# A change to a kernel

A Trainium2 kernel in Tile. Each change is traced through the code before it is run; then its result is given, and at the end why.

## The inputs

From the reference program:

~~~python
kernel_name = 'mk_adj_preln_d4_adj_512_9f3484'
~~~

The reference program's inputs, by name, type and shape:

~~~text
x: float32 [3327, 512]
adj: int32 [3327, 3327]
L0_gnn_W: float32 [8, 512, 64]
L0_gnn_a1: float32 [8, 64]
L0_gnn_a2: float32 [8, 64]
L1_gnn_W: float32 [512, 512]
L1_gnn_a_l: float32 [4, 128]
L1_gnn_a_r: float32 [4, 128]
L2_gnn_W: float32 [512, 512]
L2_gnn_a: float32 [1, 8, 128]
L3_gnn_W_self: float32 [512, 512]
L3_gnn_b_self: float32 [512]
L3_gnn_W_nb: float32 [512, 512]
L3_gnn_b_nb: float32 [512]
L3_gnn_W_comb: float32 [1024, 512]
L3_gnn_b_comb: float32 [512]
~~~

## The kernel

This version passes the check below. Parts that the changes do not touch are left out, as marked.

~~~python
from contextlib import ExitStack
import concourse.bass as bass
import concourse.tile as tile
from concourse import mybir
from concourse.masks import make_identity
from concourse._compat import with_exitstack
F32 = mybir.dt.float32
BF16 = mybir.dt.bfloat16
I32 = mybir.dt.int32
U32 = mybir.dt.uint32
FP8 = mybir.dt.float8e4
F32R = mybir.dt.float32r
AF = mybir.ActivationFunctionType
ALU = mybir.AluOpType
AX = mybir.AxisListType
PSUM = bass.MemoryType.PSUM
DRAM = bass.MemoryType.DRAM
P = 128
EPS = 1e-5
SLOPE = 0.2
S_MIN = 1e-35
BIG = 2.0 ** 30
S2_MAX = 30.0
S_CLIP = 40.0
GP_ON_DVE = [(5, 12, 19), tuple(range(18, 26)), (4, 9, 14, 19, 24)]
KIND = "bssvv"
@with_exitstack
def tile_gnn(ctx: ExitStack, tc: tile.TileContext, x, adj, W0, a01, W1, al, ar, W2, a2,
             Ws, bs, Wn, bn, Wc, bc, out):
    nc = tc.nc
    N, D = x.shape
    NT = (N + P - 1) // P
    KC = D // P
    main = ctx.enter_context(ExitStack())
    def pn(t):
        return min(P, N - t * P)
    PER = 4
    chunks = [(t, min(PER, NT - t)) for t in range(0, NT, PER)]
    where = {t0 + k: (c, k) for c, (t0, n) in enumerate(chunks) for k in range(n)}
    JG = [(0, 6), (6, 6), (12, 6), (18, 4), (22, 4)]
    JM = max(n for _, n in JG)
    jwhere = {j0 + i: (g, i) for g, (j0, n) in enumerate(JG) for i in range(n)}
    heads = [8, 4, 8]
    WMAX = PER * P
    const = main.enter_context(tc.tile_pool(name="const", bufs=1))
    dram = main.enter_context(tc.tile_pool(name="scratch", bufs=1, space=DRAM))
    ps = main.enter_context(tc.tile_pool(name="ps", bufs=2, space=PSUM))
    accs = main.enter_context(tc.tile_pool(name="accs", bufs=4, space=PSUM))
    ident = const.tile([P, P], F32, name="ident")
    make_identity(nc, ident)
    identb = const.tile([P, P], BF16, name="identb")
    nc.vector.tensor_copy(identb, ident)
    negI = const.tile([P, P], F32, name="negI")
    nc.vector.tensor_scalar(negI, ident, -1.0, None, op0=ALU.mult)
    ones_row = const.tile([16, P], F32, name="ones_row")
    nc.vector.memset(ones_row, 1.0)
    neghalf = const.tile([P, 1], F32, name="neghalf")
    nc.vector.memset(neghalf, -0.5)
    deg2 = const.tile([P, NT], F32, name="deg2")
    nc.vector.memset(deg2, 2.0)
    rdeg2 = const.tile([P, NT], F32, name="rdeg2")
    bias = const.tile([P, D], F32, name="bias")
    dg1 = const.tile([P, NT, P], FP8, name="dg1")
    flagf = const.tile([1, 1], F32, name="flagf")
    nc.vector.memset(flagf, 0.0)
    A_BUFS = [8, 6, 8]
    xs = [x] + [[dram.tile([n * P, D], F32, name=f"x{l}_{c}") for c, (_, n) in enumerate(chunks)]
                for l in range(1, 4)]
    maskd = [[dram.tile([P, nt, nj, P], FP8, name=f"mask_{c}_{g}") for g, (_, nj) in enumerate(JG)]
             for c, (_, nt) in enumerate(chunks)]
    s1d = [dram.tile([H, NT * P], F32, name=f"s1_{l}") for l, H in enumerate(heads)]
    def dims(l):
        H = heads[l]
        DA = D // H + 1
        AO = -(-(3 * DA + 1) // 8) * 8 if l != 1 else 3 * DA + 1
        return H, DA, AO, 2 * AO
    abd = []
    for l in range(3):
        H, DA, AO, HW = dims(l)
        if l == 1:
            abd.append([dram.tile([H, 2, P, nj, AO], BF16, name=f"ab{l}_{g}") if KIND[g] == "b" else
                        dram.tile([H, 2, P, nj, 2 * DA], F32, name=f"ab{l}_{g}") for g, (_, nj) in enumerate(JG)])
        else:
            abd.append([dram.tile([H, P, nj, HW], BF16, name=f"ab{l}_{g}") for g, (_, nj) in enumerate(JG)])
    y1d = [dram.tile([n * P, D], F32, name=f"y1_{c}") for c, (_, n) in enumerate(chunks)]
    y2d = [dram.tile([P, nj, 2, D], F32, name=f"y2_{g}") for g, (_, nj) in enumerate(JG)]
    Xd = [dram.tile([D, D], F32, name=f"X{i}") for i in range(2)]
    def x_rows(l, t):
        if l == 0:
            return x[t * P:t * P + pn(t), :]
        c, k = where[t]
        return xs[l][c][k * P:k * P + pn(t), :]
    mk = main.enter_context(tc.tile_pool(name="mk", bufs=6))
    work = main.enter_context(ExitStack())
    pre = work.enter_context(tc.tile_pool(name="pre", bufs=2))
    def transposed(src, pool, name, bufs=2, behind=None):
        tp = ps.tile([P, KC, P], F32, name="tp", bufs=2)
        for k in range(KC):
            tr = nc.tensor.transpose(tp[:, k, :], src[:, k * P:(k + 1) * P], ident)
            if k == 0 and behind:
                after(tr, behind)
        dst = pool.tile([P, KC, P], F32, name=name, bufs=bufs)
        nc.scalar.copy(dst, tp)
        return dst
    def after(inst, name):
        tc.add_manual_dep(inst.ins, name, mybir.DependencyInfo(mybir.DependencyClass.NoSync,
                                                               mybir.DependencyReason.SCHED_ONLY))
    stored = {}
    gone = []
    stats = []
    WW = D // 2 + 8
    def load_comb(i):
        wc = pre.tile([P, KC, 2 * WW], F32, name="w")
        wc = wc[:, :, :D]
        ld = nc.sync.dma_start(wc, Wc[i * D:(i + 1) * D, :].rearrange("(c p) o -> p c o", p=P))
        after(ld, stored["gate"])
        return wc
    class Fusion:
        def __init__(self, i, wc):
            self.i, self.wc, self.w = i, wc, {}
            self.w_src, self.b_src = ((Ws, bs), (Wn, bn))[i]
        def load(self, k, behind):
            self.w[k] = pre.tile([P, D], F32, name="xt")
            after(nc.gpsimd.dma_start(self.w[k], self.w_src[k * P:(k + 1) * P, :]), behind)
        def block(self, k, behind):
            w = self.w.pop(k)
            wT = transposed(w, pre, "hT", 2, behind)
            pw = ps.tile([P, D], F32, name="mm")
            for m in range(KC):
                nc.tensor.matmul(pw, wT[:, m, :], self.wc[:, m, :], start=(m == 0), stop=(m == KC - 1))
            nc.scalar.copy(w, pw)
            nc.gpsimd.dma_start(Xd[self.i][k * P:(k + 1) * P, :], w)
        def load_biases(self):
            if self.i == 0:
                after(nc.gpsimd.dma_start(bias, bc.partition_broadcast(P)), stored["gate"])
            self.b = pre.tile([P, KC], F32, name="bv", bufs=1)
            with nc.allow_non_contiguous_dma(reason="512 values"):
                after(nc.gpsimd.dma_start(self.b, self.b_src.rearrange("(c p) -> p c", p=P)), stored["gate"])
        def biases(self, behind):
            pb = ps.tile([P, D], F32, name="mm")
            for m in range(KC):
                mm = nc.tensor.matmul(pb, self.b[:, m:m + 1].to_broadcast([P, P]), self.wc[:, m, :],
                                      start=(m == 0), stop=(m == KC - 1))
                if m == 0:
                    after(mm, behind)
            nc.vector.tensor_add(bias, bias, pb)
    def load_mask(pool, t, g):
        hooks.done += 1
        n = pn(t)
        c, k = where[t]
        j0, nj = JG[g]
        w = min(nj * P, N - j0 * P)
        at = pool.tile([P, JM * P], BF16, name="at", bufs=3)
        if n < P:
# ... lines 155 to 160 left out
        tp = ps.tile([P, 8, P], BF16, name="tp", bufs=2)
        for j in range(nj):
            tr = nc.tensor.transpose(tp[:, j, :], at[:, j * P:(j + 1) * P], identb)
            if j == 0 and gone:
                after(tr, gone[-1])
        st = pool.tile([P, JM, P], FP8, name="st", bufs=3)
        nc.vector.tensor_scalar(st[:, :nj], tp[:, :nj], 0.0, 2.0, op0=ALU.is_gt, op1=ALU.mult, saturate=False)
        if j0 <= t < j0 + nj:
            d = pool.tile([P, P], BF16, name="d", bufs=1)
# ... lines 170 to 172 left out
    def mask_tiles(c, self_loops=False, early=False):
        t0, nt = chunks[c]
        tiles = []
        for g, (j0, nj) in enumerate(JG):
            m = mk.tile([P, PER * JM * P], FP8, name="m")
            v = m[:, :nt * nj * P].rearrange("p (k j i) -> p k j i", k=nt, j=nj)
            ld = nc.sync.dma_start(v, maskd[c][g])
            if early and c == 0:
                after(ld, stored[21])
            if self_loops:
# ... lines 183 to 189 left out
    DH = D // 8
    a_srcs = [a01, (al, ar), (a2[0, :, :DH], a2[0, :, DH:])]
    def open_layer(l):
        L = Layer()
        L.l = l
        L.to_store = []
        if l == 3:
            L.w = []
            for i in range(2):
                w = pre.tile([P, KC, 2 * WW], F32, name="w")[:, :, :D]
# ... lines 200 to 202 left out
        H = heads[l]
        DK = D // H
        H2 = H // 2
        w = pre.tile([P, KC, 2 * WW], F32, name="w")[:, :, :2 * (D // 2 + H)]
        L.w = w.rearrange("p c (f o) -> p c f o", f=2)
        av = []
        for i in range(2):
            av.append(pre.tile([P, 2, H2, DK], F32, name="h"))
# ... lines 211 to 213 left out
        for k in range(KC):
            for f in range(2):
# ... lines 216 to 219 left out
                else:
                    W = (W1, W2)[l - 1]
# ... lines 222 to 224 left out
        for i in range(2):
            for k in range(KC):
                pr = pre.tile([P, 2, H2, DK], F32, name="e" if l or i else "AB", bufs=1)
                (nc.gpsimd if l == 0 and i else nc.vector).tensor_mul(pr, L.w[:, k, :, :D // 2].rearrange("p f (g o) -> p f g o", g=H2), av[i])
                nc.vector.tensor_reduce(L.w[:, k, :, D // 2 + i * H2:D // 2 + (i + 1) * H2], pr, AX.X, ALU.add)
        L.ks2 = pre.tile([P, NT, H], F32, name="ks2")
        L.ns2 = pre.tile([P, NT, H], F32, name="ns2")
        L.s12 = pre.tile([P, NT, 2, H], F32, name="s12", bufs=1)
        nc.vector.memset(L.s12, 0.0)
        return L
    def norm(xt, pool):
        st = pre.tile([P, 6], F32, name="st")
        nc.vector.bn_stats(st, xt)
        mv = pre.tile([P, 4], F32, name="mv")
        stats.append(nc.vector.bn_aggr(mv[:, 0:2], st).ins.name)
        nc.gpsimd.tensor_scalar(mv[:, 2:3], mv[:, 1:2], EPS, None, op0=ALU.add)
        nc.gpsimd.tensor_tensor(mv[:, 2:3], mv[:, 2:3], neghalf, ALU.pow)
        nc.gpsimd.tensor_scalar(mv[:, 3:4], mv[:, 0:1], mv[:, 2:3], -1.0, op0=ALU.mult, op1=ALU.mult)
        h = pool.tile([P, D], F32, name="h", bufs=2)
        nc.scalar.activation(h, xt, AF.Relu, bias=mv[:, 3:4], scale=mv[:, 2:3])
        return h
    def high(v):
        b = v.bitcast(BF16)
        names = "abcd"[:len(v.shape) - 1]
        return b.rearrange(f"p {' '.join(names[:-1])} ({names[-1]} two) -> p {' '.join(names)} two", two=2)[..., 1]
    def pieces(L, t, AB, pool, first):
        l = L.l
        g, jj = jwhere[t]
        H, DA, AO, HW = dims(l)
        o, two = (t % 2, 2) if first else (0, 1)
        if o == 0:
            L.pt = pool.tile([P, H, 2, two, AO] if l == 1 else [P, H, two, HW], BF16, name="pt", bufs=3 if first else 2)
# ... lines 257 to 259 left out
        def dst(s, a):
            if l == 1:
                return pt[:, :, a, o, s * DA:(s + 1) * DA]
            return pt[:, :, o, a * AO + s * DA:a * AO + (s + 1) * DA]
        r = pool.tile([P, 2, H, DA], F32, name="r", bufs=2 if first else 1)
# ... lines 265 to 271 left out
        js = slice(jj + 1 - two, jj + 1)
        if o == two - 1 and l == 1:
            for a in range(2):
                L.to_store.append((abd[l][g][:, a, :, js, :].rearrange("h p j w -> p h j w"), pt[:, :, a]))
        elif first and o == two - 1:
            stored[t] = nc.sync.dma_start(abd[l][g][:, :, js, :].rearrange("h p j w -> p h j w"), pt).ins.name
        elif o == two - 1:
            L.to_store.append((abd[l][g][:, :, js, :].rearrange("h p j w -> p h j w"), pt))
    def project(L, t, hT, pool, first):
# ... lines 281 to 283 left out
        H, DA, AO, HW = dims(l)
        DK, H2 = DA - 1, H // 2
        pws = []
        for f in range(2):
            pw = (accs if first else ps).tile([P, D // 2 + H], F32, name="acc" if first else "mm")
            for k in range(KC):
                L.mm = nc.tensor.matmul(pw, hT[:, k, :], L.w[:, k, f, :], start=(k == 0), stop=(k == KC - 1)).ins.name
            nc.vector.tensor_scalar(L.s12[:n, t, :, f * H2:(f + 1) * H2],
                                    pw[:n, D // 2:].rearrange("p (i h) -> p i h", i=2), -S_CLIP, S_CLIP,
                                    op0=ALU.max, op1=ALU.min)
            pws.append(pw)
        s2 = L.s12[:, t, 1, :]
        AB = pool.tile([P, 2, H, DA], F32, name="AB", bufs=2 if first else 1)
# ... lines 297 to 303 left out
        if l == 1 and KIND[g] != "b":
            for f in range(2):
                hs = slice(f * H2, (f + 1) * H2)
                pt = pool.tile([P, H2, 2, 2, DA], F32R, name="pt", bufs=2)
# ... lines 308 to 318 left out
    def project_last(L, t, hT, i, behind=None):
# ... lines 320 to 322 left out
        pw = ps.tile([P, D], F32, name="mm")
        for k in range(KC):
            mm = nc.tensor.matmul(pw, hT[:, k, :], L.w[i][:, k, :], start=(k == 0), stop=(k == KC - 1))
            if k == 0 and behind:
                after(mm, behind)
        L.mm = mm.ins.name
        if i == 0:
            def add():
                y = pre.tile([P, D], F32, name="AB", bufs=1)
                sm = nc.vector.tensor_add(y, pw, bias)
                if behind:
                    after(sm, stats[-chunks[-1][1]])
                nc.sync.dma_start(y1d[c][kk * P:kk * P + n, :], y[:n])
            if behind:
                return add
            add()
        else:
            pt = pre.tile([P, 2, D], F32R, name="pt")
# ... lines 341 to 343 left out
    def send_s1(L, t, pool, first):
        H = heads[L.l]
        tps = ps.tile([H, P], F32, name="mm" if first else "tp", bufs=2)
        nc.tensor.transpose(tps, L.s12[:, t, 0, :], ident)
        s1t = pool.tile([8, P], F32, name="s1t", bufs=2)
        nc.scalar.copy(s1t[:H], tps)
        (nc.sync if first else nc.gpsimd).dma_start(s1d[L.l][:, t * P:(t + 1) * P], s1t[:H])
    def node_stages(L, t, get_x, pool, first=False):
        q = {}
        late = L.l == 3 and t >= NT - 4
        def s0():
            q["h"] = norm(get_x(), pool)
        def s1():
            behind = (L.mm if t == NT - 1 and not first else gone[-1]) if gone else None
            q["hT"] = transposed(q["h"], mp, "A", A_BUFS[2], behind) if late else transposed(q["h"], pool, "hT", 2, behind)
        def s2():
            if L.l == 3:
                project_last(L, t, q["hT"], 1)
            else:
                project(L, t, q["hT"], pool, first)
        def s3():
            if L.l != 3:
                for to, pt in L.to_store:
                    nc.sync.dma_start(to, pt)
                L.to_store = []
                send_s1(L, t, pool, first)
            elif late:
                left.append(lambda: project_last(L, t, q["hT"], 0, gone[-1]))
            else:
                project_last(L, t, q["hT"], 0)
        return [s0, s1, s2, s3] if first else [s0, lambda: None, s1, s2, s3]
    def close_terms(L):
        l = L.l
        H = heads[l]
        s2v = L.s12[:, :, 1, :].rearrange("p t h -> p h t")
        ex = pre.tile([P, 2 * H], F32, name="ex", bufs=1)
        nc.vector.tensor_reduce(ex[:, :H], s2v, AX.X, ALU.max)
        nc.vector.tensor_reduce(ex[:, H:], s2v, AX.X, ALU.min)
        nc.vector.tensor_scalar(ex[:, H:], ex[:, H:], -1.0, None, op0=ALU.mult)
        tp = ps.tile([2 * H, P], F32, name="tp", bufs=2)
        nc.tensor.transpose(tp, ex, ident)
        m = pre.tile([16, 1], F32, name="mx", bufs=1)
        nc.vector.tensor_reduce(m[:2 * H], tp, AX.X, ALU.max)
        dgm = pre.tile([16, 16], F32, name="dgm", bufs=1)
        nc.vector.tensor_scalar(dgm[:2 * H, :2 * H], ident[:2 * H, :2 * H], m[:2 * H], None, op0=ALU.mult)
        pM = ps.tile([P, 2 * H], F32, name="mm")
        nc.tensor.matmul(pM, ones_row[:2 * H, :], dgm[:2 * H, :2 * H], start=True, stop=True)
        M = pre.tile([P, 2 * H], F32, name="M", bufs=1)
        nc.vector.tensor_copy(M, pM)
        fl = pre.tile([1, 1], F32, name="fl", bufs=1)
# ... lines 394 to 396 left out
        L.c = pre.tile([P, NT, 2, H], F32, name="cpm")
        Mb = M[:, None, :H].to_broadcast([P, NT, H])
        s1v = L.s12[:, :, 0, :]
        uv = pre.tile([P, D], F32, name="e", bufs=1)
# ... lines 401 to 403 left out
        nc.vector.tensor_sub(L.c[:, :, 0, :], v, u)
        nc.vector.scalar_tensor_tensor(L.c[:, :, 0, :], Mb, -1.0, L.c[:, :, 0, :], op0=ALU.mult, op1=ALU.min)
        nc.vector.tensor_add(v, v, Mb)
        nc.vector.tensor_max(v, v, u)
        nc.vector.tensor_scalar(L.c[:, :, 1, :], v, -1.0, None, op0=ALU.mult)
        nc.scalar.activation(L.c, L.c, AF.Exp)
    class Hooks:
        def __init__(self):
            self.masks, self.tiles, self.flying, self.done = [], [], [], 0
        def run(self, every, n, masks=1):
            for st in list(self.flying):
                st.pop(0)()
                if not st:
                    self.flying.remove(st)
            if self.tiles and n % every == 0:
                st = self.tiles.pop(0)
                st.pop(0)()
                self.flying.append(st)
            for _ in range(masks):
                if self.masks:
                    self.masks.pop(0)()
        def drain(self):
            while self.tiles or self.flying:
                self.run(1, 0, 0)
    def real(a, g, ks, th):
        nj = JG[g][1]
        k0, k1 = ks[0], ks[-1] + 1
        t = mp.tile([P, 2, JM, P], F32R, name="t6", bufs=4)
        (nc.scalar.copy if KIND[g] == "s" else nc.vector.tensor_copy)(t[:, :k1 - k0, :nj], th[a][g][:, k0:k1])
        return t
    ahead = {}
    def load_pieces(L, pool, g, h):
        nj = JG[g][1]
        HW = dims(L.l)[3]
        tl = pool.tile([P, JM * HW], BF16, name="ab", bufs=7)
        v = tl[:, :nj * HW].rearrange("p (j w) -> p j w", j=nj)
        return v, nc.sync.dma_start(v, abd[L.l][g][h])
    def attention(L, hooks, open_next, close):
        l = L.l
        H, DA, AO, HW = dims(l)
        DK = DA - 1
        masks = mask_tiles(0, l == 1, l == 0)
        for c, (t0, nt) in enumerate(chunks):
            W = nt * P
            last = c + 1 == len(chunks)
            A = [mp.tile([P, D], F32, name="A", bufs=A_BUFS[l]) for _ in range(nt)]
            hook = 0
            for h in range(H):
                if last and h == H - 1:
                    for k in range(nt):
                        x_last[t0 + k] = load_x(l, t0 + k, mp, "A", A_BUFS[l], behind=gone[-1])
                    fusion = close()
                    if fusion:
                        fusion.load_biases()
                        fusion.load(0, gone[-1])
                        fusion.load(1, gone[-1])
                s1b = rp.tile([P, WMAX], F32, name="s1b", bufs=2)
                nc.sync.dma_start(s1b[:, :W], s1d[l][h, t0 * P:t0 * P + W].partition_broadcast(P))
                ab = []
                for a in range(2 if l == 1 else 1):
                    row = []
                    for g, (_, nj) in enumerate(JG):
                        if l == 1:
                            tl = mp.tile([P, JM * 2 * DA], F32R, name="ab", bufs=7)
                            two = KIND[g] != "b"
                            w = 2 * DA if two else AO
                            v = (tl if two else tl.bitcast(BF16))[:, :nj * w].rearrange("p (j w) -> p j w", j=nj)
                            ld = nc.sync.dma_start(v.bitcast(F32) if two else v, abd[l][g][h, a])
                        else:
                            v, ld = ahead.pop(g) if g in ahead else load_pieces(L, mp if l else bp, g, h)
                        row.append(v)
                    ab.append(row)
                if c == 0 and h == 1:
                    stored["gate"] = ld.ins.name
                    N_ = open_next()
                s1v = s1b[:, :W].rearrange("p (k i) -> p k i", k=nt)
                th, flip = [[], []], []
                for g, (j0, nj) in enumerate(JG):
                    pt = mp.tile([P, PER * JM * P], FP8, name="tht", bufs=11 if l == 1 else 7)
                    gt = pt if l == 1 else mp.tile([P, PER * JM * P], FP8, name="gt", bufs=7)
                    gv = gt[:, :nt * nj * P].rearrange("p (k j i) -> p k j i", k=nt, j=nj)
                    pv = pt[:, :nt * nj * P].rearrange("p (k j i) -> p k j i", k=nt, j=nj)
                    for jj in range(nj):
                        j = j0 + jj
                        if j in GP_ON_DVE[l]:
                            nc.vector.tensor_scalar(gv[:, :, jj, :], s1v, L.ns2[:, j, h:h + 1], 2.0,
                                                    op0=ALU.is_gt, op1=ALU.mult, saturate=False)
                        else:
                            nc.scalar.activation(gv[:, :, jj, :], s1v, AF.Relu, bias=L.ks2[:, j, h:h + 1], scale=BIG,
                                                 saturate=False)
                    flat = "p k j i -> p (k j i)"
                    mu = masks[g].rearrange(flat).bitcast(U32)
                    gu = gt[:, :nt * nj * P].bitcast(U32)
                    pu = pt[:, :nt * nj * P].bitcast(U32)
                    nc.vector.tensor_tensor(pu, gu, mu, ALU.bitwise_and)
                    if l == 1:
                        flip.append((pu, mu))
                    else:
                        nc.vector.tensor_tensor(gu, pu, mu, ALU.bitwise_xor)
                    th[0].append(pv)
                    th[1].append(gv)
                R = mp.tile([P, PER, 2, DA], F32, name="R", bufs=1)
                deg = l == 0 and h == 0
                for a in range(2 if l == 1 else 1):
                    passes = [(range(k0, min(nt, k0 + 2)), range(NT)) for k0 in range(0, nt, 2)]
                    if c == 0 and h == 0 and a == 0:
                        cut = JG[-1][0]
                        passes = [(ks, range(0, cut)) for ks, _ in passes] + [(ks, range(cut, NT)) for ks, _ in passes]
                    acc = {}
                    for ks, js in passes:
                        thr = {}
                        for j in js:
                            g, jj = jwhere[j]
                            if l == 1 and KIND[g] != "b" and g not in thr:
                                thr[g] = real(a, g, ks, th)
                            for k in ks:
                                if j == 0:
                                    acc[k] = accs.tile([P, 512], F32, name="acc")
                                if g in thr:
                                    mm = nc.tensor.matmul(acc[k][:, :2 * DA], thr[g][:, k - ks[0], jj, :], ab[a][g][:, jj, :],
                                                     start=(j == 0), stop=(j == NT - 1), skip_group_check=True)
                                elif l == 1:
                                    mm = nc.tensor.matmul(acc[k][:, :3 * DA], th[a][g][:, k, jj, :], ab[a][g][:, jj, :3 * DA],
                                                     start=(j == 0), stop=(j == NT - 1), skip_group_check=True)
                                else:
                                    o = 1 if deg else 0
                                    nc.tensor.matmul(acc[k][:, :3 * DA + o], th[0][g][:, k, jj, :],
                                                     ab[0][g][:, jj, :3 * DA + o], start=(j == 0), stop=False,
                                                     skip_group_check=True)
                                    mm = nc.tensor.matmul(acc[k][:, AO:AO + 3 * DA + o], th[1][g][:, k, jj, :],
                                                     ab[0][g][:, jj, AO:AO + 3 * DA + o], start=False, stop=(j == NT - 1),
                                                     skip_group_check=True)
                            if j == JG[3][0]:
                                late = mm.ins.name
                        if l == 2 and last and h == H - 1:
                            load_y2(yp, 0, late)
                        if js[-1] != NT - 1:
                            continue
                        for k in ks:
                            if l == 1:
                                nc.vector.tensor_reduce(R[:, k, a, :], acc[k][:, :3 * DA].rearrange("p (s d) -> p d s", s=3),
                                                        AX.X, ALU.add)
                            else:
                                v = acc[k][:, :2 * AO].rearrange("p (a w) -> p a w", a=2)[:, :, :3 * DA]
                                nc.vector.tensor_reduce(R[:, k], v.rearrange("p a (s d) -> p a d s", s=3), AX.X, ALU.add)
                            if deg:
                                n = pn(t0 + k)
                                nc.vector.tensor_reduce(deg2[:n, t0 + k:t0 + k + 1],
                                                        acc[k][:n, 3 * DA:AO + 3 * DA + 1:AO], AX.X, ALU.add)
                        gone.append(mm.ins.name)
                        hooks.run(1 if last else 3, hook, 2 if hook % 2 and c == 0 or hook % 3 == 0 and c else 1)
                        hook += 1
                    if a == 0:
                        for pu, mu in flip:
                            nc.vector.tensor_tensor(pu, pu, mu, ALU.bitwise_xor)
                if c == 0 and h == 0:
                    close_terms(L)
                Rv = R[:, :nt]
                nc.vector.tensor_mul(Rv, Rv, L.c[:, t0:t0 + nt, :, h:h + 1].to_broadcast([P, nt, 2, DA]))
                num = R[:, :, 0, :]
                nc.vector.tensor_add(num[:, :nt], Rv[:, :, 0, :], Rv[:, :, 1, :])
                rc = mp.tile([P, PER, 1], F32, name="rc")
                nc.vector.tensor_scalar(rc[:, :nt], num[:, :nt, DK:DA], S_MIN, None, op0=ALU.max)
                nc.vector.reciprocal(rc[:, :nt], rc[:, :nt])
                for k in range(nt):
                    nc.vector.tensor_scalar(A[k][:, h * DK:(h + 1) * DK], num[:, k, :DK], rc[:, k], None, op0=ALU.mult)
                if deg:
                    dv = slice(t0, t0 + nt)
                    nc.vector.tensor_scalar(rdeg2[:, dv], deg2[:, dv], 2.0, None, op0=ALU.max)
                    nc.vector.reciprocal(rdeg2[:, dv], rdeg2[:, dv])
                if h == H - 2 and not last:
                    while l == 0 and hooks.done < (t0 + nt + chunks[c + 1][1]) * len(JG):
                        hooks.masks.pop(0)()
                    nmasks = mask_tiles(c + 1, l == 1)
            masks = nmasks
            hooks.tiles += [node_stages(N_, t0 + k, lambda t=t0 + k, a=A[k]: finish(l, t, a), pre) for k in range(nt)]
        hooks.run(1, 0, 0)
        fusion = close()
        if fusion:
            for k in range(2):
                fusion.block(k, gone[-1])
            fusion.biases(gone[-1])
        adds = run_left()
        hooks.drain()
        for add in adds:
            add()
        if fusion:
            for k in range(2, KC):
                fusion.load(k, gone[-1])
                fusion.block(k, gone[-1])
        for add in run_left():
            add()
    y2 = []
    def load_y2(pool, g, name=None):
        tl = pool.tile([P, JG[g][1], 2, D], F32R, name=f"y2_{g}", bufs=1)
        ld = nc.gpsimd.dma_start(tl.bitcast(F32), y2d[g])
        if name:
            tc.add_manual_dep(ld.ins, name, mybir.DependencyInfo(mybir.DependencyClass.Sync,
                                                                 mybir.DependencyReason.DATA))
        y2.append(tl)
    x_last = {}
    def load_x(l, t, pool, *name, behind=None):
        n = pn(t)
        xt = pool.tile([P, D], F32, name=name[0], bufs=name[1])
        if n < P:
            st = (nc.gpsimd if behind else nc.vector).memset(xt, 0.0)
            if behind:
                after(st, behind)
        ld = (nc.gpsimd if behind else nc.sync).dma_start(xt[:n], x_rows(l, t))
        if behind:
            after(ld, behind)
        return xt
    def finish(l, t, a):
        n = pn(t)
        xt = x_last.pop(t) if t in x_last else load_x(l, t, pre, "xt", 2)
        e = pre.tile([P, D], F32, name="e", bufs=1)
        nc.scalar.activation(e, a, AF.Relu, scale=-1.0)
        nc.scalar.activation(e, e, AF.Exp, scale=-1.0)
        nc.vector.scalar_tensor_tensor(e, e, -1.0, a, op0=ALU.add, op1=ALU.max)
        nc.gpsimd.tensor_add(xt, xt, e)
        nc.gpsimd.dma_start(x_rows(l + 1, t), xt[:n])
        return xt
    hooks = Hooks()
    def lay_out(pool, *tags):
        for name, n, dt, bufs in tags:
            pool.tile([P, n], dt, name=name, bufs=bufs)
    left = []
    def run_left():
        adds = [project() for project in left]
        left.clear()
        return adds
    rp = work.enter_context(tc.tile_pool(name="rows", bufs=1))
    lay_out(rp, ("s1b", WMAX, F32, 2))
    masking = ExitStack()
    bp = masking.enter_context(tc.tile_pool(name="pieces", bufs=1))
    lay_out(bp, ("ab", JM * 400, BF16, 7))
    ip = masking.enter_context(tc.tile_pool(name="masks", bufs=1))
    with tc.tile_pool(name="first", bufs=1) as fp:
        lay_out(fp, ("pt", 16 * 400, BF16, 3), ("AB", 1040, F32, 2), ("r", 1040, F32, 2), ("hT", D, F32, 2))
        xa = []
        def first_x(t, lead=6):
            while len(xa) < min(NT, t + lead):
                u = len(xa)
                xt = fp.tile([P, D], F32, name="xt", bufs=7)
                if pn(u) < P:
                    nc.vector.memset(xt, 0.0)
                nc.sync.dma_start(xt[:pn(u)], x_rows(0, u))
                xa.append(xt)
            return xa[t]
        first_x(0, 2)
        L = open_layer(0)
        hooks.masks = [lambda t=t, g=g: load_mask(ip, t, g) for t in range(NT) for g in range(len(JG))]
        hooks.tiles = [node_stages(L, t, lambda t=t: first_x(t), fp, True) for t in range(NT)]
        n = 0
        while hooks.tiles or hooks.flying:
            hooks.run(1, 0, 1 if n >= 4 and hooks.done < 20 else 0)
            for g, (j0, nj) in enumerate(JG[:-1]):
                if n == j0 + nj + 2:
                    ahead[g] = load_pieces(L, bp, g, 0)
            n += 1
    A, R = [("A", D, F32, n) for n in A_BUFS], ("R", PER * 2 * 129, F32, 1)
    ab, gt, tht = ("ab", JM * 400, BF16, 7), ("gt", PER * JM * P, FP8, 7), ("tht", PER * JM * P, FP8, 7)
    tags = [[A[0], R, tht, ("gap", 15 * 1024, FP8, 1), gt],
            [A[1], ("ab", JM * 258, F32R, 7), R, ("t6", 2 * JM * P, F32R, 4), tht[:3] + (11,)],
            [A[2], ab, ("R", PER * 2 * 65, F32, 1), tht, gt]]
    hooks.masks = [lambda t=t, g=g: load_mask(ip, t, g) for t in range(NT) for g in range(len(JG))][hooks.done:]
    for l in range(3):
        att = ExitStack()
        if l == 2:
            yp = main.enter_context(tc.tile_pool(name="early", bufs=1, side="right", reuse_waits="tile"))
        mp = att.enter_context(tc.tile_pool(name=f"att{l}", bufs=1, reuse_waits="tile"))
        lay_out(mp, *tags[l])
        nxt = []
        def open_next():
            nxt.extend([open_layer(l + 1), Fusion(l, load_comb(l)) if l < 2 else None])
            return nxt[0]
        def close():
            return nxt[1]
        attention(L, hooks, open_next, close)
        att.close()
        if l == 0:
            masking.close()
        L = nxt[0]
    dm = const.tile([P, 1], F32, name="dm")
    nc.vector.tensor_reduce(dm, deg2, AX.X, ALU.min)
    dt = ps.tile([1, P], F32, name="tp", bufs=2)
    nc.tensor.transpose(dt, dm, ident)
    dr = const.tile([1, 1], F32, name="dr")
    nc.vector.tensor_reduce(dr, dt, AX.X, ALU.min)
    nc.vector.tensor_scalar(dr, dr, 1.0, None, op0=ALU.is_lt)
    nc.vector.tensor_max(flagf, flagf, dr)
    work.close()
    with tc.tile_pool(name="agg", bufs=1, reuse_waits="tile") as op:
# ... lines 697 to 700 left out
        def own_rows(t):
            n = pn(t)
            c, k = where[t]
            y1 = op.tile([P, D], F32, name="y1", bufs=3)
            nc.sync.dma_start(y1[:n], y1d[c][k * P:k * P + n, :])
            xt = op.tile([P, D], F32, name="xo", bufs=3)
            nc.sync.dma_start(xt[:n], x_rows(3, t))
            rows[t] = y1, xt
# ... lines 709 to 713 left out
        for c, (t0, nt) in enumerate(chunks):
            masks = m0 if c == 0 else mask_tiles(c)
            kss = [range(nt)] if c == 0 else [[k] for k in range(nt)]
            for ks in kss:
                acc = {k: accs.tile([P, 512], F32, name="acc") for k in ks}
                for g, (j0, nj) in enumerate(JG):
                    for k in ks:
                        mf = op.tile([P, JM, P], F32R, name="mf", bufs=6)
# ... lines 722 to 725 left out
                        for jj in range(nj):
                            for s in range(2):
                                nc.tensor.matmul(acc[k], mf[:, jj, :], y2[g][:, jj, s, :],
                                                 start=(j0 + jj == 0 and s == 0), stop=(j0 + jj == NT - 1 and s == 1))
                for k in ks:
                    t = t0 + k
# ... lines 732 to 735 left out
                    o = op.tile([P, D], F32, name="o", bufs=3)
# ... lines 737 to 739 left out
    flag = const.tile([1, 1], I32, name="flag")
    nc.vector.tensor_copy(flag, flagf)
    wide = nc.values_load(flag, min_val=0, max_val=1, skip_runtime_bounds_check_because="a comparison gives 0 or 1")
    main.close()
    with tc.If(wide > 0):
        general_path(tc, x, adj, W0, a01, W1, al, ar, W2, a2, Ws, bs, Wn, bn, Wc, bc, out)
DOWN, UP = 2.0 ** -64, 2.0 ** 64
@with_exitstack
def general_path(ctx: ExitStack, tc: tile.TileContext, x, adj, W0, a01, W1, al, ar, W2, a2,
                 Ws, bs, Wn, bn, Wc, bc, out):
    nc = tc.nc
    N, D = x.shape
    NT = (N + P - 1) // P
    KC = D // P
    HD = 8
    DH = D // HD
    DA = DH + 1
    def pn(t):
        return min(P, N - t * P)
    per = 6
    chunks, t0 = [], 0
    n_ch = (NT + per - 1) // per
    for c in range(n_ch):
        n = (NT - t0 + (n_ch - c) - 1) // (n_ch - c)
        chunks.append((t0, n))
        t0 += n
    wid = [min(N, (t0 + n) * P) - t0 * P for t0, n in chunks]
    WMAX = max(n for _, n in chunks) * P
    where = {t0 + k: (c, k) for c, (t0, n) in enumerate(chunks) for k in range(n)}
    def splits(w):
        return [(s, min(512, w - s)) for s in range(0, w, 512)]
    const = ctx.enter_context(tc.tile_pool(name="gp_const", bufs=1))
    dram = ctx.enter_context(tc.tile_pool(name="gp_scratch", bufs=1, space=DRAM))
    ps = ctx.enter_context(tc.tile_pool(name="gp_ps", bufs=2, space=PSUM))
    accs = ctx.enter_context(tc.tile_pool(name="gp_accs", bufs=2, space=PSUM))
    maskT = [const.tile([P, NT, n * P], FP8, name=f"maskT{c}") for c, (_, n) in enumerate(chunks)]
    ident = const.tile([P, P], F32, name="ident")
    make_identity(nc, ident)
    identb = const.tile([P, P], BF16, name="identb")
    nc.vector.tensor_copy(identb, ident)
    ones_b = const.tile([P, 1], BF16, name="ones_b")
    nc.vector.memset(ones_b, 1.0)
    neghalf = const.tile([P, 1], F32, name="neghalf")
    nc.vector.memset(neghalf, -0.5)
    rdeg = const.tile([P, NT], F32, name="rdeg")
    iso = const.tile([P, NT], F32, name="iso")
    xs = [x] + [[dram.tile([n * P, D], F32, name=f"gx{l}_{c}") for c, (_, n) in enumerate(chunks)]
                for l in range(1, 4)]
    def x_rows(l, t):
        if l == 0:
            return x[t * P:t * P + pn(t), :]
        c, k = where[t]
        return xs[l][c][k * P:k * P + pn(t), :]
    def layernorm_relu(pool, l, t):
        n = pn(t)
        xt = pool.tile([P, D], F32, name="xt", bufs=3)
        nc.sync.dma_start(xt[:n], x_rows(l, t))
        st = pool.tile([P, 6], F32, name="st")
        nc.vector.bn_stats(st[:n], xt[:n])
        mv = pool.tile([P, 4], F32, name="mv")
# ... lines 800 to 804 left out
        h = pool.tile([P, D], F32, name="h")
        nc.scalar.activation(h[:n], xt[:n], AF.Relu, bias=mv[:n, 3:4], scale=mv[:n, 2:3])
        return h
    def transposed(pool, src, n, name):
        tp = ps.tile([P, KC, P], F32, name="tp")
        for k in range(KC):
            nc.tensor.transpose(tp[:, k, :n], src[:n, k * P:(k + 1) * P], ident[:n, :n])
        dst = pool.tile([P, KC, P], F32, name=name)
        nc.vector.tensor_copy(dst[:, :, :n], tp[:, :, :n])
        return dst
    att = ExitStack()
    ap_ = att.enter_context(tc.tile_pool(name="gp_att", bufs=1))
    wh = ap_.tile([P, NT, HD, DA], F32, name="wh")
    nc.gpsimd.memset(wh[:, :, :, DH:DA], 1.0)
    s2a = ap_.tile([P, NT, HD], F32, name="s2a")
    nc.vector.memset(s2a, 0.0)
    s2b = ap_.tile([P, NT, HD], F32, name="s2b")
    wmean = ap_.tile([P, D], F32, name="wmean")
    inv_n = ap_.tile([P, P], F32, name="inv_n")
    nc.vector.memset(inv_n, 1.0 / N)
    dg = [ap_.tile([P, NT, P], FP8, name=f"dg{i}") for i in range(2)]
    negI = ap_.tile([P, P], F32, name="negI")
    nc.vector.tensor_scalar(negI, ident, -1.0, None, op0=ALU.mult)
    QT = 7
    def load_mask(pool, t):
# ... lines 830 to 832 left out
        for j0 in range(0, NT, QT):
            nj = min(QT, NT - j0)
            w = min(nj * P, N - j0 * P)
            at = pool.tile([P, QT * P], BF16, name="at", bufs=3)
            if n < P:
# ... lines 838 to 841 left out
            tp = ps.tile([P, 8, P], BF16, name="tp")
# ... lines 843 to 848 left out
    def degree(t):
        n = pn(t)
        c, k = where[t]
        dp = ps.tile([P, 1], F32, name="mm")
        for j in range(NT):
            m = pn(j)
            nc.tensor.matmul(dp[:n], maskT[c][:m, j, k * P:k * P + n], ones_b[:m],
                             start=(j == 0), stop=(j == NT - 1))
        nc.vector.tensor_scalar(iso[:n, t:t + 1], dp[:n], 0.5, None, op0=ALU.is_lt)
        nc.vector.tensor_scalar(rdeg[:n, t:t + 1], dp[:n], 1.0, None, op0=ALU.max)
        nc.vector.reciprocal(rdeg[:n, t:t + 1], rdeg[:n, t:t + 1])
    def set_diagonal(which):
        for t in range(NT):
            c, k = where[t]
            nc.gpsimd.tensor_copy(maskT[c][:, t, k * P:(k + 1) * P], dg[which][:, t, :])
    def exact_maximum(H, pool, u):
        for c, (t0, nt) in enumerate(chunks):
            w_ = wid[c]
            cm = pool.tile([P, per, HD], F32, name="cm")
            for h in range(H):
                run = pool.tile([P, WMAX], F32, name="run", bufs=1)
                nc.vector.memset(run, -0.5)
                for j in range(NT):
                    m = pn(j)
                    z = pool.tile([P, WMAX], F32, name="z", bufs=1)
                    nc.vector.tensor_scalar(z[:m, :w_], maskT[c][:m, j, :w_], 0.5, s2a[:m, j, h:h + 1],
                                            op0=ALU.subtract, op1=ALU.min)
                    nc.vector.tensor_max(run[:m, :w_], run[:m, :w_], z[:m, :w_])
                for k in range(nt):
                    n = pn(t0 + k)
                    tp = ps.tile([P, P], F32, name="tp")
                    nc.tensor.transpose(tp[:n], run[:, k * P:k * P + n], ident)
                    nc.vector.tensor_reduce(cm[:n, k, h:h + 1], tp[:n], AX.X, ALU.max)
            for k in range(nt):
                n = pn(t0 + k)
                tp = ps.tile([HD, P], F32, name="tp")
# ... lines 885 to 887 left out
    def row_terms(l, H, pool, s1, rows):
        u = pool.tile([HD, N], F32, name="u", bufs=1)
        exact_maximum(H, pool, u)
        for s in range(0, N, 512):
            n = min(512, N - s)
            uc, s1c = u[:H, s:s + n], s1[:H, s:s + n]
            nc.vector.tensor_add(uc, uc, s1c)
            cb = pool.tile([HD, 512], F32, name="cb")
            nc.vector.scalar_tensor_tensor(cb[:H, :n], uc, SLOPE, uc, op0=ALU.mult, op1=ALU.max)
            r = pool.tile([HD, 2, 512], F32, name="r")
# ... lines 898 to 901 left out
    def attention(l, H, w_src, a_src):
        DK = D // H
        sub = HD // H
        rows = dram.tile([H, 2, N], F32, name=f"growterms{l}")
        with tc.tile_pool(name=f"gp_pre{l}", bufs=2) as pre:
            w = pre.tile([P, KC, D], F32, name="w", bufs=1)
# ... lines 908 to 910 left out
            wa = pre.tile([P, 2, KC, HD], F32, name="wa", bufs=1)
            with tc.tile_pool(name=f"gp_score{l}", bufs=2) as sp:
                for i in range(2):
                    ab = sp.tile([P, H, DK], F32, name="ab")
                    nc.scalar.dma_start(ab, a_src[i].partition_broadcast(P))
                    for k in range(KC):
                        pr = sp.tile([P, H, DK], F32, name="pr")
                        nc.vector.tensor_mul(pr, w[:, k, :].rearrange("p (g o) -> p g o", g=H), ab)
                        nc.vector.tensor_reduce(wa[:, i, k, :H], pr, AX.X, ALU.add)
            s1 = pre.tile([HD, N], F32, name="s1", bufs=1)
            def project(lp, t, hT):
                n = pn(t)
                pw = ps.tile([P, D], F32, name="mm")
# ... lines 924 to 926 left out
                p2 = ps.tile([P, HD], F32, name="mm")
# ... lines 928 to 931 left out
                p1 = ps.tile([HD, P], F32, name="mm")
# ... lines 933 to 935 left out
            with tc.tile_pool(name=f"gp_ln{l}", bufs=2) as lp:
# ... lines 937 to 949 left out
            if l != 1:
                pm = ps.tile([P, D], F32, name="mm")
# ... lines 952 to 955 left out
            with tc.tile_pool(name=f"gp_rows{l}", bufs=2) as rp:
                row_terms(l, H, rp, s1, rows)
        with tc.tile_pool(name=f"gp_main{l}", bufs=2) as mp:
            def normalise(c, g, acc, A):
                _, nt = chunks[c]
                w_ = wid[c]
                ev = mp.tile([DA, WMAX], F32, name="ev")
                nc.scalar.copy(ev[:, :w_], acc[:DA, :w_])
                tp = ps.tile([P, nt, DA], F32, name="tp")
                for k in range(nt):
                    n = min(P, w_ - k * P)
                    nc.tensor.transpose(tp[:n, k, :], ev[:, k * P:k * P + n], ident[:DA, :DA])
                rc = mp.tile([P, per, 1], F32, name="rc")
# ... lines 969 to 973 left out
            def finish(c, A):
                t0, nt = chunks[c]
                for k in range(nt):
                    t = t0 + k
                    n = pn(t)
                    xt = mp.tile([P, D], F32, name="xt")
# ... lines 980 to 983 left out
                    e = mp.tile([P, D], F32, name="e")
# ... lines 985 to 989 left out
            def groups(c):
                nt = chunks[c][1]
                last = wid[c] - (nt - 1) * P
                return [(0, nt, P)] if last == P else [(0, nt - 1, P), (nt - 1, nt, last)]
            todo = []
            for c, (t0, nt) in enumerate(chunks):
                w_ = wid[c]
                A = mp.tile([P, per, D], F32, name="A", bufs=1)
                for h in range(H):
                    rb = mp.tile([P, 2, WMAX], F32, name="rb")
                    nc.sync.dma_start(rb[:, :, :w_], rows[h, :, t0 * P:t0 * P + w_].partition_broadcast(P))
                    acc = [accs.tile([P, WMAX], F32, name="acc") for _ in range(sub)]
                    for j in range(NT):
                        m = pn(j)
                        y = mp.tile([P, WMAX], F32, name="y", bufs=3)
                        nc.vector.scalar_tensor_tensor(y[:m, :w_], rb[:m, 0, :w_], s2a[:m, j, h:h + 1],
                                                       rb[:m, 1, :w_], op0=ALU.add, op1=ALU.max)
                        nc.vector.scalar_tensor_tensor(y[:m, :w_], maskT[c][:m, j, :w_], 0.5, y[:m, :w_],
                                                       op0=ALU.subtract, op1=ALU.min)
                        p = mp.tile([P, WMAX], F32, name="p", bufs=3)
                        nc.scalar.activation(p[:m, :w_], y[:m, :w_], AF.Exp, bias=s2b[:m, j, h:h + 1], scale=UP)
# ... lines 1011 to 1022 left out
    def head_blocks(w):
        return lambda k: w[:, k * P:(k + 1) * P, :].rearrange("h p o -> p h o")
    def plain_blocks(w):
        return lambda k: w[k * P:(k + 1) * P, None, :]
# ... lines 1027 to 1032 left out
    gp = ctx.enter_context(tc.tile_pool(name="gp_agg", bufs=1))
    wx = [gp.tile([P, KC, D], F32, name=f"wx{i}") for i in range(2)]
    bias = gp.tile([P, D], F32, name="bias")
    with tc.tile_pool(name="gp_fuse", bufs=1) as fp:
        wc = fp.tile([P, 2 * KC, D], F32, name="wc")
        nc.scalar.dma_start(wc, Wc.rearrange("(c p) o -> p c o", p=P))
        b = fp.tile([P, 2, KC], F32, name="b")
        nc.scalar.dma_start(bias, bc.partition_broadcast(P))
        for i, (w_src, b_src) in enumerate(((Ws, bs), (Wn, bn))):
            with nc.allow_non_contiguous_dma(reason="512 values"):
                nc.scalar.dma_start(b[:, i, :], b_src.rearrange("(c p) -> p c", p=P))
            w = fp.tile([P, KC, D], F32, name="w", bufs=2)
            nc.scalar.dma_start(w, w_src.rearrange("(c p) o -> p c o", p=P))
            for k in range(KC):
                wT = transposed(fp, w[:, k, :], P, "wT")
                pw = ps.tile([P, D], F32, name="mm")
# ... lines 1049 to 1051 left out
        pb = ps.tile([P, D], F32, name="mm")
# ... lines 1053 to 1056 left out
    hp = ctx.enter_context(tc.tile_pool(name="gp_hs", bufs=1))
    hs = hp.tile([P, NT, 3, D], BF16, name="hs")
    with tc.tile_pool(name="gp_ln3", bufs=2) as lp:
# ... lines 1060 to 1066 left out
    with tc.tile_pool(name="gp_out", bufs=2) as op:
        def aggregate(t):
            n = pn(t)
            c, k = where[t]
            pa = accs.tile([P, D], F32, name="acc")
            for j in range(NT):
                m = pn(j)
                for s in range(3):
                    nc.tensor.matmul(pa[:n], maskT[c][:m, j, k * P:k * P + n], hs[:m, j, s, :],
                                     start=(j == 0 and s == 0), stop=(j == NT - 1 and s == 2))
            ag = op.tile([P, D], F32, name="ag")
            nc.scalar.activation(ag[:n], pa[:n], AF.Copy, scale=rdeg[:n, t:t + 1])
            return t, ag
        def dense(t, ag):
            n = pn(t)
            tp = ps.tile([P, KC, P], F32, name="tp")
# ... lines 1083 to 1086 left out
            hT = op.tile([P, KC, P], F32, name="hT")
            nc.vector.tensor_copy(hT[:, :, :n], tp[:, :, :n])
            aT = transposed(op, ag, n, "aT")
            po = ps.tile([P, D], F32, name="mm")
            for i, v in enumerate((hT, aT)):
                for k in range(KC):
                    nc.tensor.matmul(po[:n], v[:, k, :n], wx[i][:, k, :],
                                     start=(i == 0 and k == 0), stop=(i == 1 and k == KC - 1))
            xt = op.tile([P, D], F32, name="xt")
            nc.sync.dma_start(xt[:n], x_rows(3, t))
            o = op.tile([P, D], F32, name="o")
# ... lines 1098 to 1100 left out
        held = None
# ... lines 1102 to 1107 left out
_INS = ["x", "adj", "L0_gnn_W", "L0_gnn_a1", "L0_gnn_a2", "L1_gnn_W", "L1_gnn_a_l", "L1_gnn_a_r", "L2_gnn_W",
        "L2_gnn_a", "L3_gnn_W_self", "L3_gnn_b_self", "L3_gnn_W_nb", "L3_gnn_b_nb", "L3_gnn_W_comb", "L3_gnn_b_comb"]
_OUT = ((3327, 512), "float32")
def kernel(**inputs):
# ... lines 1112 to 1118 left out
    for name in _INS:
        a = _np.ascontiguousarray(inputs[name])
        arrays[f"in_{name}_dram"] = a
        args.append(nc.dram_tensor(f"in_{name}_dram", a.shape, _mybir.dt.from_np(a.dtype), kind="ExternalInput").ap())
    out = nc.dram_tensor("out_0_dram", _OUT[0], _mybir.dt.from_np(_np.dtype(_OUT[1])), kind="ExternalOutput").ap()
# ... lines 1124 to 1129 left out
~~~

## The check

Each version is built for the chip and then run in the instruction-level simulator with its race detector on. The run must end, and the outputs must be finite and agree with the reference within bounds. A version can fail by a data race, a semaphore race, a deadlock, NaN or inf, wrong values, a read of memory that it has not written, or a refusal by the build. The simulator fills memory that was never written with NaN and refuses most reads of bytes that still belong to an earlier tile. Tile gives a tile its slot at its first write; tiles of one tag take their slots in the order in which the code first writes them, while other ready work may be reordered; a deadlock over slots is found when the kernel is built. The race detector takes semaphore waits and drains, with what follows from them, as order. Queue order serves between TensorE's matmuls and transposes, except in the row-tile case below; on another engine it does not order a compute instruction's write after an earlier compute instruction's read, whatever the distance. It also counts as data races, when nothing orders them, two engines on one PSUM bank and 32-partition quadrant, reads included; two matmuls from different row tiles of one tiling mode into one bank and quadrant; and two Pool instructions in which different Q7 cores both read or both write the same 16 partitions, the cores being counted from each operand's start partition. A wait on an engine's compute instruction covers its earlier compute instructions. Most reads of SBUF or PSUM bytes last written under another tensor's name are refused, padding included.

## Change 1, to the kernel above

~~~diff
--- before.py
+++ after.py
@@ -35,7 +35,7 @@
     def pn(t):
         return min(P, N - t * P)
     PER = 4
-    chunks = [(t, min(PER, NT - t)) for t in range(0, NT, PER)]
+    chunks = [(0, 4), (4, 4), (8, 4), (12, 4), (16, 4), (20, 3), (23, 3)]
     where = {t0 + k: (c, k) for c, (t0, n) in enumerate(chunks) for k in range(n)}
     JG = [(0, 6), (6, 6), (12, 6), (18, 4), (22, 4)]
     JM = max(n for _, n in JG)
@@ -535,7 +535,7 @@
                                                      skip_group_check=True)
                             if j == JG[3][0]:
                                 late = mm.ins.name
-                        if l == 2 and last and h == H - 1:
+                        if l == 2 and last and h == H - 1 and ks[-1] == nt - 1:
                             load_y2(yp, 0, late)
                         if js[-1] != NT - 1:
                             continue
@@ -551,7 +551,7 @@
                                 nc.vector.tensor_reduce(deg2[:n, t0 + k:t0 + k + 1],
                                                         acc[k][:n, 3 * DA:AO + 3 * DA + 1:AO], AX.X, ALU.add)
                         gone.append(mm.ins.name)
-                        hooks.run(1 if last else 3, hook, 2 if hook % 2 and c == 0 or hook % 3 == 0 and c else 1)
+                        hooks.run(2 if last else 3, hook, 2 if hook % 2 and c == 0 or hook % 3 == 0 and c else 1)
                         hook += 1
                     if a == 0:
                         for pu, mu in flip:
~~~

### Trace

1. The hunks, in order.
 - Hunk 1: `chunks` becomes five fours, then (20,3),(23,3). This touches `where`, the DRAM tiles `xs`, `maskd`, `y1d`, the `A` and `x_last` slots, `s1b`, and `stats[-chunks[-1][1]]`.
 - Hunk 2: `load_y2` is guarded by `ks[-1] == nt - 1`.
 - Hunk 3: in the last chunk tiles start at every second hook.

2. Coverage. NT = ceil(3327/128) = 26, and 5·4+3+3 = 26. `where[22]`=(5,2), `where[23]`=(6,0), `where[25]`=(6,2). The DRAM tiles take their sizes from the same list, so chunk 6 has 384 rows and k=2 fits. The s1 load covers 2944..3328, exactly NT·P. The widest chunk is still PER, so `WMAX`, `R`, `m`, `tht` and `gt` hold it. FP8 views have 3·nj·128 bytes, a multiple of 4 for the U32 bitcast.

3. Do masks arrive in time? The pop loop at c=4 asks for (16+4+3)·5 = 115, and at c=5 for (20+3+3)·5 = 130, which is every mask. No pop meets an empty list. `done<20` still serves chunk 0 of four tiles.

4. Passes. nt=3 gives ks = range(0,2) and range(2,3), a one-tile pass that is new. In `real`, `t[:, :1, :nj]` is written from `th[..][:, 2:3]`, and the matmul reads index k-ks[0]=0: only written bytes. Four real groups meet four `t6` slots. Three `acc` tiles per head fit the four-slot rotation.

5. `load_y2`: in layer 2's last head, the first pass has ks[-1]=1 and skips; the second has 2 = nt-1 and loads once. `late` was set at j=18 of that same pass. Without the guard `y2` would get group 0 twice; with it `y2` keeps one entry.

6. Hooks in the last chunk. Layers 0 and 2: 8 heads × 2 = 16 hooks. Layer 1: 4 heads × 2 signs × 2 = 16. Tiles 20, 21, 22 start at hooks 0, 2, 4; tile 22 reaches s3 at hook 8. All finish before the last head (hook 14, or 12 in layer 1).

7. Do the `A` slots run out in layer 1, with six? Chunk 5 writes its three after head 0, when hooks 0 and 3 have put two chunk-4 finishes in place: 2 left + 3 = 5. Chunk 6 follows hooks 0 and 2: 1 + 3 = 4. By the last head chunk 5 is read out; 3 `A` + 3 `x_last` = 6, exactly full. The next users are the finishes, which only read or update them. No cycle.

8. Layer 2, eight slots. Late tiles are t≥22. Order: three A, hT22 (hook 6), three x_last: 7. hT23 is the eighth. hT24 needs a release, supplied by `finish(23)` reading A[0] and by norm reading x_last 23; neither needs hT24. hT25 likewise follows 24's finish.

9. PSUM tag `mm`, two slots. The first `run_left` now holds one pw (t=22) until its add. During the drain, pw for 24 may need pw22's release. The add is ordered after `stats[-3]`, tile 23's bn_aggr, which needs no `mm` slot. This closes.

10. The second `run_left` projects 23, 24 and 25 before any add is traced: three pw tiles on two slots. Does the third block for ever? Its first matmul waits for add23, which reads pw23, bias and the single `AB` slot freed by y22's store. None depends on pw25, and the add is on VectorE, not behind TensorE work. The list before the change already held two pw over the drain's first `mm` write, with adds traced later; the dependency graph is acyclic in both.

11. Tile 25's transpose goes behind `L.mm`. In the drain run where 25 reaches s1, 24 has just done s2, so the name is 24's last matmul, an earlier instruction that does not need hT25.

12. Pre tag `xt`, two slots: finishes 20..22 come before `fusion.load(0)` and `(1)`; chunk 6's finishes use `x_last`. In those layers the two weights are consumed by `block` with no `xt` tile between.

13. Lines inside `load_mask`, `mask_tiles`, `project_last` and the aggregation setup are left out; the printed calls pass t, c, k consistently.

14. No new operand kind, engine or bank sharing appears, and tile dependencies generate the waits. The riskiest access is the third `mm` write in the final `run_left`, closed by add23 depending only on finished work. The forecast is a pass, with slot deadlock the residual risk.

Verdict before the run: it passes the check (chance of passing: 85 in 100).

### Result

The version passed the check. It also gave the right result on a Trainium2 chip.

## Why change 1 passed

A near version deadlocked:

~~~text
DeadlockException: Deadlock detected!
Tile y2_0_46490 (needed by I-46491, InstDMACopy from kernel.py::599) is waiting for a slot of tag 'y2_0' (without tag= or offset=, a tile's tag is its name) of pool 'early' (bufs=1); all of that tag's slots are held by y2_0_46433.
Tile y1_46943 (needed by I-46944, InstDMACopy from kernel.py::705) is waiting for a slot of tag 'y1' (without tag= or offset=, a tile's tag is its name) of pool 'agg' (bufs=3); all of that tag's slots are held by y1_46667, y1_46671, y1_46675.
[cut]
~~~

From that version to this one:

~~~diff
--- before.py
+++ after.py
@@ -536,5 +536,5 @@
                             if j == JG[3][0]:
                                 late = mm.ins.name
-                        if l == 2 and last and h == H - 1:
+                        if l == 2 and last and h == H - 1 and ks[-1] == nt - 1:
                             load_y2(yp, 0, late)
                         if js[-1] != NT - 1:
~~~

Chunk 6 now has three tiles, so `for k0 in range(0, nt, 2)` gives the last head of layer 2 two passes, k = 0, 1 and then k = 2. With two tiles, as before the change, there was one pass. `load_y2` stands inside the pass loop and takes a new tile `y2_0` with `bufs=1` on each call. The test `ks[-1] == nt - 1` is false for the first pass (1 against 2) and true for the second, so one tile is made. `late` is by then the matmul at j = 18 of that second pass.

The near version lacks only this test. Its message shows the effect: `y2_0_46490` waits for the slot that `y2_0_46433` holds. Each call also runs `y2.append(tl)`, and the printed aggregation reads `y2[g]`, so the first tile is still wanted by matmuls traced later, and likely cannot be released before the second load. The `y1` wait on three held tiles is likely a consequence of the same block in the aggregation. The rule comes from the message: a tile waits while all slots of its tag are held. The old kernel was protected by its two-tile last chunk.

The trace in hindsight. The forecast was right. Step 5 decided it: it counted the passes and found one load. It named the doubled list entry without the guard, but not the slot deadlock that the message shows.

Step 4 is false in "Three `acc` tiles per head": layer 1 runs two signs, so a head there writes six, three per sign. The conclusion about the four-slot rotation survives.

The counts of hooks, `A` slots and late tiles in steps 6 to 8 recount correctly. The pass settles the open doubts of steps 9 and 10: three `mm` tiles on two slots in the second `run_left` do not block. Step 13 rested on left-out lines.

To carry over. When a change to chunk sizes alters how many passes an inner loop makes, check each once-only allocation guarded by outer indices alone, and count its calls against the tag's `bufs`.
